# A change to a kernel

A Trainium2 kernel in raw Bass. Each change is traced through the code before it is run; then its result is given, and at the end why.

## The inputs

The reference program's inputs, by name, type and shape:

~~~text
x: float32 [16, 128, 128]
ctx_2048: float32 [16, 128, 256]
itok_Bx1_68_817: int32 [16, 1]
mask_BxS2_if0: int32 [16, 128]
L0_xattn_b: float32 [128]
L0_ffn_Wr: float32 [8, 128]
L0_ffn_Wqkv: float32 [8, 128, 384]
L0_ffn_Wo: float32 [8, 128, 128]
L1_xattn_W_in: float32 [128, 128]
L1_xattn_b_in: float32 [128]
L1_xattn_g_res: float32 [128]
L1_xattn_g_init: float32 [256]
L1_ffn_q_nw: float32 [255, 128]
L1_ffn_q_nb: float32 [255]
L1_ffn_q_w1: float32 [256, 128, 16]
L1_ffn_q_b1: float32 [256, 16]
L1_ffn_q_w2: float32 [256, 16, 128]
L1_ffn_q_b2: float32 [256, 128]
L1_ffn_k_nw: float32 [255, 128]
L1_ffn_k_nb: float32 [255]
L1_ffn_k_w1: float32 [256, 128, 16]
L1_ffn_k_b1: float32 [256, 16]
L1_ffn_k_w2: float32 [256, 16, 128]
L1_ffn_k_b2: float32 [256, 128]
L1_ffn_v_nw: float32 [255, 128]
L1_ffn_v_nb: float32 [255]
L1_ffn_v_w1: float32 [256, 128, 16]
L1_ffn_v_b1: float32 [256, 16]
L1_ffn_v_w2: float32 [256, 16, 128]
L1_ffn_v_b2: float32 [256, 128]
L1_ffn_f_nw: float32 [255, 128]
L1_ffn_f_nb: float32 [255]
L1_ffn_f_w1: float32 [256, 128, 16]
L1_ffn_f_b1: float32 [256, 16]
L1_ffn_f_w2: float32 [256, 16, 128]
L1_ffn_f_b2: float32 [256, 128]
L2_xattn_Wq: float32 [128, 1024]
L2_xattn_Wkv: float32 [256, 2048]
L2_xattn_null_kv: float32 [2, 64]
L2_xattn_Wout: float32 [1024, 128]
L2_xattn_ln_scale: float32 [128]
L2_xattn_ln_bias: float32 [128]
L2_ffn_router_w: float32 [16, 128]
L2_ffn_bias: float32 [16]
L2_ffn_gate_w: float32 [16, 128, 128]
L2_ffn_up_w: float32 [16, 128, 128]
L2_ffn_down_w: float32 [16, 128, 128]
L2_ffn_sh_gate_w: float32 [128, 256]
L2_ffn_sh_up_w: float32 [128, 256]
L2_ffn_sh_down_w: float32 [256, 128]
L3_xattn_w_qkv: float32 [384, 128]
L3_xattn_w_proj: float32 [128, 128]
L3_xattn_b_proj: float32 [128]
L3_ffn_gate_w: float32 [8, 128]
L3_ffn_w1: float32 [8, 512, 128]
L3_ffn_b1: float32 [8, 512]
L3_ffn_w2: float32 [8, 128, 512]
L3_ffn_b2: float32 [8, 128]
~~~

## The kernel

This version passes the check below. Parts that the changes do not touch are left out, as marked.

~~~python
from contextlib import ExitStack, contextmanager
import numpy as np
import concourse.bass as bass
from concourse import mybir
F32 = mybir.dt.float32
I32 = mybir.dt.int32
U32 = mybir.dt.uint32
ALU = mybir.AluOpType
ACT = mybir.ActivationFunctionType
AX = mybir.AxisListType
P = 128
B = 16
T = 128
D = 128
CTX = 256
LANES = 2
LN_EPS = 1e-5
NEG = -1e30
ROPE_HALF, ROPE_N, ROPE_BASE = 32, 64, 10000.0
E0, K0 = 8, 16
NODES, LEAVES, LW = 255, 256, 16
LOGP = -0.001
# ... lines 23 to 52 left out
class Phase:
    def __init__(self, nc, name):
        self.nc, self.name, self.ctx, self.sems = nc, name, ExitStack(), []
    def sb(self, name, shape, dt=F32):
        return self.ctx.enter_context(self.nc.sbuf_tensor(f"{self.name}_{name}", shape, dt))
    def ps(self, name, shape):
        return self.ctx.enter_context(self.nc.psum_tensor(f"{self.name}_{name}", shape, F32))
# ... lines 60 to 63 left out
    def close(self):
        self.nc.clear_and_free_semaphores(self.sems)
        self.nc.all_engine_barrier()
        self.ctx.close()
@contextmanager
def phase(nc, name):
    ph = Phase(nc, name)
    yield ph
    ph.close()
class Steps:
    def __init__(self, eng, sem):
        self.eng, self.sem, self.n = eng, sem, 0
    def __call__(self, ins):
        self.n += 1
# ... lines 78 to 86 stand in the diff
    ve, vo = S.stats[:, :, 2], S.stats[:, :, 5]
    step(v.tensor_tensor(S.mean[:, :], me, mo, ALU.add))
    step(v.tensor_tensor(S.dif[:, :], me, mo, ALU.subtract))
    step(v.tensor_scalar(S.mean[:, :], S.mean[:, :], 0.5, None, ALU.mult))
    step(v.tensor_tensor(S.var[:, :], ve, vo, ALU.add))
    step(v.scalar_tensor_tensor(out=S.dif[:, :], in0=S.dif[:, :], scalar=0.25, in1=S.dif[:, :],
                                op0=ALU.mult, op1=ALU.mult))
    step(v.scalar_tensor_tensor(out=S.var[:, :], in0=S.var[:, :], scalar=1.0 / D, in1=S.dif[:, :],
                                op0=ALU.mult, op1=ALU.add))
# ... lines 96 to 99 left out
def skewed(eng, first, second, body_starts=None):
# ... lines 101 to 106 left out
    with eng.Fori(0, B // LANES - 1) as i:
# ... lines 108 to 120 left out
        ins = v.tensor_tensor(xn_all[:, part, :], S.x[:, part, :], S.mean[:, part].unsqueeze(2).broadcast_to(shape), ALU.subtract)
# ... lines 122 to 129 left out
        ins = v.bn_stats(S.stats[:, b, :], S.x[:, b, :])
# ... lines 131 to 133 left out
def small_head_attention(nc, S, name, own_keys, seq_len=None, bias=None, weights=None, context=None, contextT=None):
    HEADS, DH = 16, 8
    SETS = 2 if own_keys else 1
    HPC = 512 // (SETS * P)
    CHUNKS = HEADS // HPC
    with phase(nc, name) as ph:
        lanes = range(LANES)
        xn_all = ph.sb("xn_all", [P, B, D])
# ... lines 142 to 147 left out
        probs = [ph.sb(f"probs{l}", [P, HEADS, SETS, P]) for l in lanes]
        probsT = [ph.sb(f"probsT{l}", [P, HEADS, SETS, P]) for l in lanes]
        vals = [ph.sb(f"vals{l}", [P, SETS, HEADS, DH + 1]) for l in lanes]
# ... lines 151 to 153 left out
        psA = [ph.ps(f"psA{l}", [P, 1024]) for l in lanes]
        psB = [ph.ps(f"psB{l}", [P, 512]) for l in lanes]
        psO = [ph.ps(f"psO{l}", [P, 512]) for l in lanes]
        dve_step = ph.sem("dve_step")
        stats_done, pow_ready, vals_ready, normed = (ph.sem(n) for n in ("stats_done", "pow_ready", "vals_ready", "normed"))
        (xn_ready, xnT_ready, q_ready, keys_ready, scores_ready, shifted, exp_ready, turned, probsT_ready, out_ready) = (
            [ph.sem(f"{n}{l}") for l in lanes] for n in (
                "xn_ready", "xnT_ready", "q_ready", "keys_ready", "scores_ready", "shifted", "exp_ready", "turned",
                "probsT_ready", "out_ready"))
# ... lines 163 to 175 left out
        with nc.Block() as block:
# ... lines 177 to 209 left out
            def _(v):
# ... lines 211 to 222 left out
                def shift(c):
                    def stage(j, l):
# ... lines 225 to 227 left out
                        v.wait_ge(scores_ready[l], 1 + j * CHUNKS + c + 1)
                        if own_keys:
                            step(v.tensor_reduce(mx[l][:, heads], ps, AX.XY, ALU.max))
                            v.tensor_tensor(pr, ps, mx[l][:, heads].unsqueeze(2).unsqueeze(3)
                                            .broadcast_to([P, HPC, SETS, P]), ALU.subtract).then_inc(shifted[l], 1)
# ... lines 233 to 238 left out
                def divided(j, l):
                    b = j * LANES + l
                    ov = psO[l][:, 0:HEADS * (DH + 1)].rearrange("p (h d) -> p h d", d=DH + 1)
                    v.wait_ge(out_ready[l], 1 + j + 1)
# ... lines 243 to 264 left out
            def _(a):
                a.wait_ge(vals_ready, 2)
                def turned_x(j, l):
                    b = j * LANES + l
                    a.wait_ge(out_ready[l], 1 + j)
                    a.activation(vals[l][:, 0, :, 0:DH],
                                 S.ctx[:, bass.ds(b, 1), P:2 * P].rearrange("p o (h d) -> p (o h) d", d=DH), ACT.Copy)
                    a.wait_ge(xnT_ready[l], 1 + j + 1)
                    if not own_keys:
                        a.activation(qT[l][:, :], psB[l][:, 0:T], ACT.Copy, scale=DH ** -0.5).then_inc(q_ready[l], 1)
                    else:
                        a.activation(xnT[l][:, :], psB[l][:, 0:T], ACT.Copy).then_inc(xnT_sb_ready[l], 1)
                def qkv(j, l):
                    a.wait_ge(qkv_ready[l], j + 1)
                    a.activation(keys[l][:, 1, :], psA[l][:, T:2 * T], ACT.Copy)
                    a.activation(qT[l][:, :], psA[l][:, 0:T], ACT.Copy, scale=DH ** -0.5)
                    a.activation(vals[l][:, 1, :, 0:DH],
                                 psA[l][:, 2 * T:3 * T].rearrange("p (h d) -> p h d", d=DH), ACT.Copy).then_inc(q_ready[l], 1)
                def exp_and_turned(c):
                    def stage(j, l):
                        if 2 <= c <= CHUNKS + 1:
                            a.wait_ge(turned[l], j * CHUNKS + c - 1)
                            a.activation(probsT[l][:, (c - 2) * HPC:(c - 1) * HPC, :, :].rearrange("p j s k -> p (j s k)"),
                                         psB[l][:, :], ACT.Copy).then_inc(probsT_ready[l], 1)
                        if c < CHUNKS:
                            pr = probs[l][:, c * HPC:(c + 1) * HPC, :, :]
                            a.wait_ge(shifted[l], j * CHUNKS + c + 1)
                            if own_keys:
                                a.activation(pr, pr, ACT.Exp).then_inc(exp_ready[l], 1)
                            else:
                                for h in range(c * HPC, (c + 1) * HPC):
                                    row = probs[l][:, h, 0, :]
                                    ins = a.activation(row, row, ACT.Exp, bias=mx[l][:, h:h + 1])
                                ins.then_inc(exp_ready[l], 1)
                    return stage
                def turned_o(j, l):
                    a.wait_ge(oT_ready[l], j + 1)
                    a.activation(oT[l][:, :], psB[l][:, 0:T], ACT.Copy).then_inc(oT_sb_ready[l], 1)
                if own_keys:
                    skewed(a, [turned_x, qkv, nothing] + [exp_and_turned(c) for c in range(5)],
# ... lines 305 to 309 left out
            def _(t):
                for l in lanes:
                    t.sem_inc(xnT_ready[l], 1)
                    t.sem_inc(out_ready[l], 1)
                    t.sem_inc(scores_ready[l], 1)
                def turn_x(j, l):
                    t.wait_ge(xn_ready[l], j + 1)
                    t.transpose(psB[l][:, 0:T], xn[l][:, :], S.ident).then_inc(xnT_ready[l], 1)
                def qkv(j, l):
                    t.wait_ge(xnT_sb_ready[l], j + 1)
                    t.matmul(psA[l][:, 0:T], weights["wqT"], xnT[l][:, :], start=True, stop=True)
                    t.matmul(psA[l][:, T:2 * T], weights["wkT"], xnT[l][:, :], start=True, stop=True)
                    t.matmul(psA[l][:, 2 * T:3 * T], xnT[l][:, :], weights["wvT"], start=True,
# ... lines 323 to 328 stand in the diff
                                t.wait_ge(shifted[l], j * CHUNKS + c - 1)
                            for k in range(HPC):
                                mm = t.matmul(psA[l][:, bank(c)].rearrange("p (j n) -> p j n", j=HPC)[:, k, :],
# ... lines 332 to 354 stand in the diff
                    t.transpose(psB[l][:, 0:T], osb[l][:, :, :].rearrange("p h d -> p (h d)"),
                                S.ident).then_inc(oT_ready[l], 1)
                def project(j, l):
                    t.wait_ge(oT_sb_ready[l], j + 1)
                    t.matmul(psO[l][:, 0:D], oT[l][:, :], weights["wprojT"], start=True,
# ... lines 360 to 365 left out
def expert_choice_attention(nc, S, name, ins):
    W3 = 3 * D
    WIDE = 4
    G = B * E0 * K0
    with phase(nc, name) as ph:
        lanes = range(WIDE)
        wr = ph.sb("wr", [P, E0])
        wqkv = ph.sb("wqkv", [P, E0, W3])
        wswap = ph.sb("wswap", [P, E0, 2, ROPE_N])
        wo = ph.sb("wo", [P, E0, D])
        n1 = ph.sb("n1", [P, B, D])
        gates = ph.sb("gates", [P, B, 1 + E0])
# ... lines 378 to 383 left out
        taken = ph.sb("taken", [P, G])
        pick = [ph.sb(f"pick{l}", [P, P]) for l in lanes]
        pickT = [ph.sb(f"pickT{l}", [P, P]) for l in lanes]
        xn = [ph.sb(f"xn{l}", [P, D]) for l in lanes]
        cols = ph.sb("cols", [P, B, 1 + E0])
        gathT = ph.sb("gathT", [P, E0, B, K0])
        cosg = ph.sb("cosg", [ROPE_N, E0, B, K0])
        sing = ph.sb("sing", [ROPE_N, E0, B, K0])
        QT = ph.sb("QT", [P, E0, B, K0])
        KT = ph.sb("KT", [P, E0, B, K0])
        VT = ph.sb("VT", [P, E0, B, K0])
        QS = ph.sb("QS", [ROPE_N, E0, B, K0])
        KS = ph.sb("KS", [ROPE_N, E0, B, K0])
        AVT = ph.sb("AVT", [P, E0, B, K0])
        OUTT = ph.sb("OUTT", [P, E0, B, K0])
        q1 = [ph.sb(f"q1{l}", [P, P]) for l in lanes]
# ... lines 400 to 406 stand in the diff
        dve_step, act_step = ph.sem("dve_step"), ph.sem("act_step")
        stats_done, pow_ready, w_loaded = ph.sem("stats_done"), ph.sem("pow_ready"), ph.sem("w_loaded")
        xn_ready, xnT_ready, xnT_sb, logits_ready = (ph.sem(n) for n in ("xn_ready", "xnT_ready", "xnT_sb", "logits_ready"))
# ... lines 410 to 414 left out
        with nc.Block() as block:
# ... lines 416 to 425 left out
            def _(v):
                step = Steps(v, dve_step)
                layer_norm_coefficients(v, step, S, stats_done, pow_ready)
                step(v.tensor_copy(gates[:, :, 0], S.iota_col.broadcast_to([P, B])))
                normalized(v, step, S, n1, pow_ready, normed, 1)
                v.wait_ge(normed, 1)
                with v.Fori(0, B // WIDE) as i:
# ... lines 433 to 440 left out
                    for l in lanes:
                        b = i * WIDE + l
                        v.wait_ge(logits_ready, b + 1)
                        v.tensor_copy(gates[:, b, 1:1 + E0], ps[2 * l + 1][:, 0:E0]).then_inc(logits_sb, 1)
# ... lines 445 to 448 left out
                v.tensor_copy(left[:, :].rearrange("p (b e) -> p b e", e=E0), gv).then_inc(gates_ready, 1)
# ... lines 450 to 457 left out
                v.tensor_tensor(spread[:, :].rearrange("p (c k) -> p c k", k=K0),
                                top_f[:, :].unsqueeze(1).broadcast_to([P, P, K0]),
                                S.ident.unsqueeze(2).broadcast_to([P, P, K0]), ALU.mult).then_inc(spread_ready, 1)
# ... lines 461 to 487 left out
        with nc.Block() as block:
            @block.vector
            def _(v):
# ... lines 491 to 509 left out
                v.wait_ge(qkv_sb, 2 * E0)
# ... lines 511 to 516 left out
            def _(a):
                for e in range(E0):
# ... lines 519 to 522 left out
                    a.activation(VT[:, e, :, :].rearrange("p b k -> p (b k)"), p4[1][:, 0:256], ACT.Copy).then_inc(qkv_sb, 1)
                    a.wait_ge(qkv_mm, 2 * e + 2)
                    a.activation(QS[:, e, :, :].rearrange("p b k -> p (b k)"), p4[2][0:ROPE_N, 0:256], ACT.Copy)
                    a.activation(KS[:, e, :, :].rearrange("p b k -> p (b k)"), p4[2][0:ROPE_N, 256:512],
                                 ACT.Copy).then_inc(qkv_sb, 1)
            @block.tensor
            def _(t):
                with t.Fori(0, B // WIDE) as i:
                    for l in lanes:
# ... lines 532 to 536 left out
                        t.matmul(ps[2 * l + 1][0:ROPE_N, 0:P], S.cos, pick[l][:, :], start=True, stop=True)
                        t.matmul(ps[2 * l + 1][0:ROPE_N, P:2 * P], S.sin, pick[l][:, :], start=True,
                                 stop=True).then_inc(gath_ready, 1)
                t.wait_ge(gath_free, 1 + B)
                for e in range(E0):
# ... lines 542 to 550 left out
        q1_ready, s_ready, p_shift, p_exp, p_ready, p_turned, pT_ready, av_ready, av_sb = (
            ph.sem(n) for n in ("q1_ready", "s_ready", "p_shift", "p_exp", "p_ready", "p_turned", "pT_ready", "av_ready", "av_sb"))
        v_turned, vv_ready, out_mm, out_sb = ph.sem("v_turned"), ph.sem("vv_ready"), ph.sem("out_mm"), ph.sem("out_sb")
        o1_ready, o_turned, o2_ready, scat_ready = (ph.sem(n) for n in ("o1_ready", "o_turned", "o2_ready", "scat_ready"))
        dve_step3, o0_ready = ph.sem("dve_step3"), ph.sem("o0_ready")
        with nc.Block() as block:
            def rows_of(X, b):
                return X[:, :, b, :]
# ... lines 559 to 586 stand in the diff
                    step.restart()
                    for l in lanes:
                        b = i * WIDE + l
                        v.tensor_scalar(pickT[l][:, :], S.iota_row, cols[:, b, 0:1], None, ALU.is_equal).then_inc(o1_ready, 1)
# ... lines 591 to 597 left out
            def _(g):
                with g.Fori(0, B // WIDE) as i:
# ... lines 600 to 604 left out
                g.wait_ge(out_sb, E0)
                with g.Fori(0, B // WIDE) as i:
# ... lines 607 to 611 left out
            def _(a):
                a.sem_inc(av_sb, 1)
                with a.Fori(0, B // WIDE) as i:
                    for l in lanes:
                        b = i * WIDE + l
                        a.wait_ge(v_turned, 1 + b + 1)
                        a.activation(vv[l][:, :], ps[2 * l + 1][:, 0:P], ACT.Copy).then_inc(vv_ready, 1)
                    for l in lanes:
                        b = i * WIDE + l
                        a.wait_ge(p_shift, b + 1)
                        a.activation(sc[l][:, :], sc[l][:, :], ACT.Exp, bias=st[l][:, 1:2],
                                     accum_out=st[l][:, 2:3]).then_inc(p_exp, 1)
                    for l in lanes:
                        b = i * WIDE + l
                        a.wait_ge(p_turned, b + 1)
                        a.activation(pT[l][:, :], ps[2 * l][:, 0:P], ACT.Copy).then_inc(pT_ready, 1)
                    for l in lanes:
                        b = i * WIDE + l
                        a.wait_ge(av_ready, b + 1)
                        a.activation(rows_of(AVT, b), ps[2 * l][:, 0:P].rearrange("p (e k) -> p e k", k=K0),
                                     ACT.Copy).then_inc(av_sb, 1)
                for e in range(E0):
                    a.wait_ge(out_mm, e + 1)
                    a.activation(OUTT[:, e, :, :].rearrange("p b k -> p (b k)"), ps[e][:, 0:256], ACT.Copy).then_inc(out_sb, 1)
                with a.Fori(0, B // WIDE) as i:
                    for l in lanes:
                        b = i * WIDE + l
                        a.wait_ge(o_turned, 1 + b + 1)
                        a.activation(vv[l][:, :], ps[2 * l][:, 0:P], ACT.Copy).then_inc(o2_ready, 1)
            @block.tensor
            def _(t):
                t.sem_inc(v_turned, 1)
                t.sem_inc(o_turned, 1)
                with t.Fori(0, B // WIDE) as i:
                    t.wait_ge(av_sb, 1 + i * WIDE)
                    for l in lanes:
                        b = i * WIDE + l
                        t.wait_ge(q1_ready, b + 1)
                        t.matmul(ps[2 * l][:, 0:P], q1[l][:, :], rows_of(KT, b), start=True, stop=True).then_inc(s_ready, 1)
                        t.transpose(ps[2 * l + 1][:, 0:P], v1[l][:, :], S.ident).then_inc(v_turned, 1)
                    for l in lanes:
                        t.wait_ge(p_ready, i * WIDE + l + 1)
                        t.transpose(ps[2 * l][:, 0:P], sc[l][:, :], S.ident).then_inc(p_turned, 1)
# ... lines 655 to 662 left out
                t.wait_ge(out_sb, E0)
                with t.Fori(0, B // WIDE) as i:
                    for l in lanes:
                        t.wait_ge(o0_ready, i * WIDE + l + 1)
                        t.transpose(ps[2 * l][:, 0:P], v1[l][:, :], S.ident).then_inc(o_turned, 1)
# ... lines 668 to 671 left out
def patch_depool(nc, S, name, ins):
    RMS_EPS = 1e-5
    dt = float(-np.log(-np.expm1(LOGP)))
    WIDE = 4
    with phase(nc, name) as ph:
        lanes = range(WIDE)
        w_in = ph.sb("w_in", [P, D])
        b_in, g_res, g_init = ph.sb("b_in", [P, D]), ph.sb("g_res", [P, D]), ph.sb("g_init", [P, D])
        len_i = ph.sb("len_i", [P, B], I32)
        len_f = ph.sb("len_f", [P, B])
        ends = ph.sb("ends", [P, B])
        ends_neg = ph.sb("ends_neg", [P, B])
        squares = ph.sb("squares", [P, B, CTX])
        ctx_ms = ph.sb("ctx_ms", [P, B])
# ... lines 686 to 691 stand in the diff
        hT = [ph.sb(f"hT{l}", [P, T]) for l in lanes]
        hit = [ph.sb(f"hit{l}", [P, T]) for l in lanes]
        marked = [ph.sb(f"marked{l}", [P, P]) for l in lanes]
        mark = [ph.sb(f"mark{l}", [P, 1]) for l in lanes]
        plug = [ph.sb(f"plug{l}", [P, T]) for l in lanes]
        s = [ph.sb(f"s{l}", [P, D]) for l in lanes]
        psA, psB = ([ph.ps(f"{n}{l}", [P, 512]) for l in lanes] for n in ("psA", "psB"))
        dve_step, act_step, stats_done, pow_ready, loaded, lens_mm, sq_done, ctx_pow, ms_ready, rms_ready = (
            ph.sem(n) for n in ("dve_step", "act_step", "stats_done", "pow_ready", "loaded", "lens_mm", "sq_done",
                                "ctx_pow", "ms_ready", "rms_ready"))
        hit_ready, mark_ready, marked_ready, plug_mm, plug_ready, u_ready, s_mm, s_ready, h_ready, h_turned, hT_ready, sum_ready = (
            ph.sem(n) for n in ("hit_ready", "mark_ready", "marked_ready", "plug_mm", "plug_ready", "u_ready", "s_mm",
                                "s_ready", "h_ready", "h_turned", "hT_ready", "sum_ready"))
        xn_done, xsq_ready, batch_ready = (ph.sem(n) for n in ("xn_done", "xsq_ready", "batch_ready"))
        lens_ready, ctx_ms_ready = ph.sem("lens_ready"), ph.sem("ctx_ms_ready")
        with nc.Block() as block:
            @block.sync
            def _(sp):
                sp.dma_start(w_in[:, :], ins["L1_W_inT"]).then_inc(loaded, 16)
                sp.dma_start(b_in[:, :], ins["L1_xattn_b_in"].partition_broadcast(P)).then_inc(loaded, 16)
                sp.dma_start(g_res[:, :], ins["L1_xattn_g_res"].partition_broadcast(P)).then_inc(loaded, 16)
                sp.dma_start(g_init[:, :], ins["L1_xattn_g_init"][0:D].partition_broadcast(P)).then_inc(loaded, 16)
                sp.dma_start(len_i[:, :], ins["patch_lensT"]).then_inc(loaded, 16)
            @block.gpsimd
            def _(g):
                inverse_roots(g, S, stats_done, pow_ready)
                g.wait_ge(ctx_ms_ready, 1)
# ... lines 719 to 736 stand in the diff
                v.wait_ge(lens_mm, 1)
                step(v.tensor_scalar(ends[:, :], psA[0][:, 0:B], -1.0, None, ALU.add))
# ... lines 739 to 756 stand in the diff
                        b = i * WIDE + l
                        v.tensor_scalar(hit[l][:, :], S.iota_row, ends[:, bass.ds(b, 1)], None, ALU.is_equal).then_inc(hit_ready, 1)
# ... lines 759 to 780 stand in the diff
            def _(t):
                t.wait_ge(lens_ready, 1)
                t.matmul(psA[0][:, 0:B], S.upto, len_f[:, :], start=True, stop=True).then_inc(lens_mm, 1)
                t.wait_ge(batch_ready, 1)
                with t.Fori(0, B // WIDE) as i:
                    for l in lanes:
# ... lines 787 to 789 left out
                        t.matmul(psB[l][:, 0:D], S.decay, u_all[:, b, :], start=True, stop=True).then_inc(s_mm, 1)
                        t.matmul(psA[l][:, 0:1], hit[l][:, :], S.ones[:, 0:1], start=True, stop=True).then_inc(mark_ready, 1)
                    for l in lanes:
                        b = i * WIDE + l
                        t.wait_ge(s_ready, b + 1)
                        t.transpose(psB[l][:, 0:T], h[l][:, :], S.ident).then_inc(h_turned, 1)
                        t.wait_ge(marked_ready, b + 1)
                        t.matmul(psA[l][:, 0:T], marked[l][:, :], S.upto, start=True, stop=True).then_inc(plug_mm, 1)
                    for l in lanes:
                        b = i * WIDE + l
                        t.wait_ge(hT_ready, b + 1)
                        t.wait_ge(plug_ready, b + 1)
                        t.matmul(psA[l][:, 0:D], hT[l][:, :], w_in[:, :], start=True, stop=False)
                        t.matmul(psA[l][:, 0:D], plug[l][:, :], s[l][:, :], start=False, stop=True).then_inc(sum_ready, 1)
# ... lines 804 to 806 left out
def tree_routes(nc, S, name, nets, first_net, stream, leaves, node_w, node_b, gathers):
    G = 4
    with phase(nc, name) as ph:
# ... lines 810 to 817 left out
        dve_step, pool_step, loaded, x_ready, turned, xT_ready, logits_ready, leaves_ready = (
            ph.sem(n) for n in ("dve_step", "pool_step", "loaded", "x_ready", "turned", "xT_ready", "logits_ready",
                                "leaves_ready"))
        with nc.Block() as block:
# ... lines 822 to 830 left out
            def _(v):
# ... lines 832 to 838 left out
                def turned_rows(i):
                    for k in range(G):
                        v.wait_ge(turned, i * G + k + 1)
# ... lines 842 to 892 left out
            def _(t):
                t.wait_ge(loaded, 32)
                with t.Fori(0, B // G) as i:
# ... lines 896 to 898 left out
                    for k in range(G):
                        t.wait_ge(xT_ready, i * G + k + 1)
                        for n0 in range(0, nets, 2):
                            m = min(2, nets - n0)
                            at = 512 * (n0 // 2)
                            mm = t.matmul(ps[k][:, at:at + m * NODES], xT[k][:, :],
# ... lines 905 to 986 left out
def tree_attention(nc, S, name, xn3, gathers):
    with phase(nc, name) as ph:
        lanes = range(LANES)
# ... lines 990 to 996 left out
        st = [ph.sb(f"st{l}", [P, 4]) for l in lanes]
# ... lines 998 to 1000 left out
        qk_turned, qkT_ready, s_mm, shifted, p_exp, p_turned, pT_ready, att_mm = (
            ph.sem(n) for n in ("qk_turned", "qkT_ready", "s_mm", "shifted", "p_exp", "p_turned", "pT_ready", "att_mm"))
        with nc.Block() as block:
# ... lines 1004 to 1055 left out
            def _(a):
                def exps(i):
                    for l in lanes:
                        a.wait_ge(shifted, i * LANES + l + 1)
                        a.activation(pr[l][:, :], ps[4 + l][:, 0:T], ACT.Exp, bias=st[l][:, 1:2], scale=float(D) ** -0.5,
                                     accum_out=st[l][:, 2:3]).then_inc(p_exp, 1)
# ... lines 1062 to 1076 left out
            def _(t):
# ... lines 1078 to 1094 left out
                def iteration(i, before):
                    for m in range(N):
# ... lines 1097 to 1099 left out
                        for c in range(LW):
                            if c % 4 == 0:
                                t.wait_ge(diag_ready, (i * N + m) * (LW // 4) + c // 4 + 1)
                            mm = t.matmul(ps[m % 2][:, 0:D], diag[m % 2][:, c, :], slots[m][:, W2 + c * D:W2 + (c + 1) * D],
# ... lines 1104 to 1192 left out
def wide_head_attention(nc, S, name, ins):
    HEADS, DH = 16, 64
    EPS = 1e-6
    NCH = HEADS * DH // P
    HPC = 4
    CHUNKS = HEADS // HPC
    scale = DH ** -0.5
    with phase(nc, name) as ph:
        lanes = range(LANES)
# ... lines 1202 to 1211 left out
        xn_all = ph.sb("xn_all", [P, B, D])
# ... lines 1213 to 1217 left out
        vals = [ph.sb(f"vals{l}", [P, NCH, 2 * P]) for l in lanes]
        probs = [ph.sb(f"probs{l}", [P, HEADS, P]) for l in lanes]
        probsT = [ph.sb(f"probsT{l}", [P, HEADS, P]) for l in lanes]
# ... lines 1221 to 1223 left out
        st = [ph.sb(f"st{l}", [P, 6]) for l in lanes]
# ... lines 1225 to 1227 left out
        psA = [ph.ps(f"psA{l}", [P, 1024]) for l in lanes]
        psB = [ph.ps(f"psB{l}", [P, 512]) for l in lanes]
        psO = [ph.ps(f"psO{l}", [P, 512]) for l in lanes]
# ... lines 1231 to 1242 left out
        with nc.Block() as block:
# ... lines 1244 to 1393 left out
            def _(t):
# ... lines 1395 to 1432 left out
                def chunk(c):
                    def stage(j, l):
# ... lines 1435 to 1445 left out
                        if 2 <= c <= CHUNKS + 1:
# ... lines 1447 to 1449 left out
                            for k in range(HPC):
                                mm = t.transpose(psB[l][:, k * P:(k + 1) * P], probs[l][:, (c - 2) * HPC + k, :], S.ident)
                            mm.then_inc(turned[l], 1)
                        if c >= 3:
# ... lines 1454 to 1459 left out
                            for pair in (2 * (c - 3), 2 * (c - 3) + 1):
                                for k in range(2):
                                    mm = t.matmul(psO[l][:, pair % 4 * T:pair % 4 * T + T], vals[l][:, pair, k * P:(k + 1) * P],
# ... lines 1463 to 1480 left out
def normed_rows_and_logits(nc, S, ph, name, experts, w, w_dram, xT_all, logits):
    WIDE = 4
    with phase(nc, name) as pn:
        lanes = range(WIDE)
        xn_all = pn.sb("xn_all", [P, B, D])
# ... lines 1486 to 1488 left out
        normed, dve_step, stats_done, pow_ready, loaded, xn_ready, turned, xT_ready, xT_kept, logits_mm, logits_kept = (
# ... lines 1490 to 1548 left out
        ins = v.tensor_tensor(above[:, :, e, e:n], vals[:, :, e:n], mine.broadcast_to([P, B, n - e]), ALU.is_gt)
# ... lines 1550 to 1552 left out
def grouped_mixture(nc, S, name, ins):
    E, F, GROUPS, TOP_GROUPS, TOP, SHARED, SCALE = 16, 128, 4, 2, 4, 2, 2.5
    ALL = E + SHARED
    PER = E // GROUPS
    G = 4
    with phase(nc, name) as ph:
# ... lines 1559 to 1573 left out
        with phase(nc, name + "_r") as pr:
# ... lines 1575 to 1581 left out
            with nc.Block() as block:
# ... lines 1583 to 1589 left out
                def _(v):
# ... lines 1591 to 1609 left out
                    mk, bs = (x[:, :, :].rearrange("p b (g c) -> p (b g) c", c=PER) for x in (masked, biased))
# ... lines 1611 to 1622 left out
        with phase(nc, name + "_e") as pe:
# ... lines 1624 to 1630 left out
            with nc.Block() as block:
# ... lines 1632 to 1664 left out
                def _(t):
                    t.wait_ge(weights_loaded, 96)
                    def project(i, e):
                        t.wait_ge(act_ready, 1 + i * ALL + e + 1)
                        t.wait_ge(y_added, 1 + i * ALL + e - 1) if e >= 2 else t.wait_ge(y_added, 1 + i * ALL)
                        for k in range(G):
                            mm = t.matmul(ps_y[e % 2][:, k, :], act[e % 2][:, k * T:(k + 1) * T], down[:, e, :],
# ... lines 1672 to 1682 left out
def top_two_mixture(nc, S, name, ins):
    E, HID, TOP = 8, 512, 2
    HC = HID // P
    G = 4
    with phase(nc, name) as ph:
# ... lines 1688 to 1754 left out
        with phase(nc, name + "_e") as pe:
# ... lines 1756 to 1759 left out
            with nc.Block() as block:
# ... lines 1761 to 1783 left out
                def _(t):
                    t.sem_inc(y_ready, 1)
                    def project(i, e):
                        t.wait_ge(act_ready, 1 + (i * E + e + 1) * HC)
                        t.wait_ge(y_added, 1 + i * E + e - 1) if e >= 2 else t.wait_ge(y_added, 1 + i * E)
                        for k in range(G):
                            for c in range(HC):
                                mm = t.matmul(ps_y[e % 2][:, k, :], act[e % 2][:, c, k * T:(k + 1) * T], w2[:, e, c, :],
                                              start=(c == 0), stop=(c == HC - 1))
                        mm.then_inc(y_ready, 1)
                    with t.Fori(0, B // G) as i:
                        rows = xT[:, bass.ds(i * G, G), :].rearrange("p b t -> p (b t)")
# ... lines 1796 to 1802 left out
def projected_attention(nc, S, name, ins):
    with phase(nc, name + "_w") as ph:
# ... lines 1805 to 1812 left out
                sp.dma_start(wprojT[:, :], ins["L3_w_projT"]).then_inc(loaded, 16)
                sp.dma_start(b_proj[:, :], ins["L3_xattn_b_proj"].partition_broadcast(P)).then_inc(loaded, 16)
                sp.wait_ge(loaded, 48)
# ... lines 1816 to 1822 stand in the diff
            return ctx.enter_context(nc.sbuf_tensor(name, shape, dt))
        S = Shared()
        S.x = sb("x", [P, B, D])
        S.ctx = sb("ctx", [P, B, CTX])
        S.ctxT = sb("ctxT", [P, 2, B, P])
        S.stats = sb("stats", [P, B, 6])
        S.mean, S.dif, S.var, S.rstd, S.mhalf = (sb(n, [P, B]) for n in ("mean", "dif", "var", "rstd", "mhalf"))
        consts = sb("consts", [P, width])
        def const(name):
            return consts[:, at[name][0]:at[name][1]]
        S.ident, S.iota_row, S.iota_col, S.upto, S.ones = (const(n) for n in ("ident", "iota_row", "iota_col", "upto", "ones"))
        S.headmask, S.cos, S.sin, S.sameexpert = (const(n) for n in ("headmask", "cos", "sin", "sameexpert"))
# ... lines 1835 to 1841 stand in the diff
                @block.sync
                def _(sp):
                    sp.dma_start(out.rearrange("b t d -> t b d"), S.x[:, :, :]).then_inc(stored, 16)
                    sp.wait_ge(stored, 16)
def load_inputs(nc, S, ins, consts):
    with phase(nc, "load") as ph:
        x_loaded, rest_loaded, step_sem, half_set = (ph.sem(n) for n in ("x_loaded", "rest_loaded", "dve_step", "half_set"))
        with nc.Block() as block:
            @block.sync
            def _(sp):
                sp.dma_start(S.x[:, :, :], ins["x"].rearrange("b t d -> t b d")).then_inc(x_loaded, 16)
# ... lines 1853 to 1866 stand in the diff
        lambda: expert_choice_attention(nc, S, "L0f", ins),
        lambda: patch_depool(nc, S, "L1x", ins),
        lambda: routed_trees(nc, S, "L1f", ins),
        lambda: wide_head_attention(nc, S, "L2x", ins),
        lambda: grouped_mixture(nc, S, "L2f", ins),
# ... lines 1872 to 1878 stand in the diff
    g = {k: np.asarray(v) for k, v in inputs.items()}
    f = {}
    f["x"] = c(g["x"])
    f["ctx"] = c(g["ctx_2048"])
    f["ctxT"] = c(g["ctx_2048"].transpose(2, 0, 1).reshape(2, P, B, T))
# ... lines 1884 to 1887 left out
    half = np.r_[ROPE_HALF:ROPE_N, 0:ROPE_HALF]
    f["L0_ffn_Wswap"] = c(np.stack([g["L0_ffn_Wqkv"][:, :, half], g["L0_ffn_Wqkv"][:, :, D + half]], 2))
# ... lines 1890 to 1894 left out
    f["L1_ffn_nw3"] = c(np.concatenate([g[f"L1_ffn_{n}_nw"] for n in "qkv"]).T)
    f["L1_ffn_nb3"] = c(np.concatenate([g[f"L1_ffn_{n}_nb"] for n in "qkv"]))
    f["L1_ffn_nwf"] = c(g["L1_ffn_f_nw"].T)
    f["L1_ffn_nbf"] = c(g["L1_ffn_f_nb"])
    f["leaf_table"] = c(np.concatenate([np.concatenate([
# ... lines 1900 to 1920 left out
    arrays, ins = {}, {}
    for name, a in lay_out(inputs).items():
        arrays[f"in_{name}"] = a
        ins[name] = nc.dram_tensor(f"in_{name}", a.shape, mybir.dt.from_np(a.dtype), kind="ExternalInput").ap()
# ... lines 1925 to 1928 left out
~~~

## The check

Each version is built for the chip and then run in the instruction-level simulator with its race detector on. The run must end, and the outputs must be finite and agree with the reference within bounds. A version can fail by a data race, a semaphore race, a deadlock, NaN or inf, wrong values, a read of memory that it has not written, or a refusal by the build. The simulator fills memory that was never written with NaN and refuses most reads of bytes that still belong to an earlier tile.

## Change 1, to the kernel above

~~~diff
--- before.py
+++ after.py
@@ -78,9 +78,12 @@
         ins.then_inc(self.sem, 1)
         self.eng.wait_ge(self.sem, self.n)
     def restart(self):
-        self.eng.sem_clear(self.sem)
-        self.n = 0
+        if True:
+            self.eng.sem_clear(self.sem)
+            self.n = 0
 class Shared:
+    pass
+def norm_coefficients(g, v, pw, S, step, w, eps, ddof1=False):
     pass
 def layer_norm_coefficients(v, step, S, stats_done, pow_ready):
     me, mo = S.stats[:, :, 1], S.stats[:, :, 4]
@@ -323,6 +326,23 @@
                              stop=True).then_inc(qkv_ready[l], 1)
                 def chunk(c):
                     def stage(j, l):
+                        if c >= 3:
+                            if c == CHUNKS + 2:
+                                t.wait_ge(probsT_ready[l], j * CHUNKS + CHUNKS)
+                            for h in range((c - 3) * HPC, (c - 2) * HPC):
+                                for s in range(SETS):
+                                    mm = t.matmul(psO[l][:, h * (DH + 1):(h + 1) * (DH + 1)], probsT[l][:, h, s, :],
+                                                  vals[l][:, s, h, :], start=(s == 0), stop=(s == SETS - 1))
+                            if c == CHUNKS + 2:
+                                mm.then_inc(out_ready[l], 1)
+                        if 2 <= c <= CHUNKS + 1:
+                            t.wait_ge(exp_ready[l], j * CHUNKS + c - 1)
+                            if c > 2:
+                                t.wait_ge(probsT_ready[l], j * CHUNKS + c - 2)
+                            for n in range(4):
+                                h, s = (c - 2) * HPC + n // SETS, n % SETS
+                                mm = t.transpose(psB[l][:, n * P:(n + 1) * P], probs[l][:, h, s, :], S.ident)
+                            mm.then_inc(turned[l], 1)
                         if c < CHUNKS:
                             t.wait_ge(keys_ready[l], j * 4 + c * HPC // 4 + 1)
                             if c > 1:
@@ -332,23 +352,6 @@
                                               qmask[l][:, c * HPC + k, :], keys[l][:, :, :].rearrange("p s k -> p (s k)"),
                                               start=True, stop=True)
                             mm.then_inc(scores_ready[l], 1)
-                        if 2 <= c <= CHUNKS + 1:
-                            t.wait_ge(exp_ready[l], j * CHUNKS + c - 1)
-                            if c > 2:
-                                t.wait_ge(probsT_ready[l], j * CHUNKS + c - 2)
-                            for n in range(4):
-                                h, s = (c - 2) * HPC + n // SETS, n % SETS
-                                mm = t.transpose(psB[l][:, n * P:(n + 1) * P], probs[l][:, h, s, :], S.ident)
-                            mm.then_inc(turned[l], 1)
-                        if c >= 3:
-                            if c == CHUNKS + 2:
-                                t.wait_ge(probsT_ready[l], j * CHUNKS + CHUNKS)
-                            for h in range((c - 3) * HPC, (c - 2) * HPC):
-                                for s in range(SETS):
-                                    mm = t.matmul(psO[l][:, h * (DH + 1):(h + 1) * (DH + 1)], probsT[l][:, h, s, :],
-                                                  vals[l][:, s, h, :], start=(s == 0), stop=(s == SETS - 1))
-                            if c == CHUNKS + 2:
-                                mm.then_inc(out_ready[l], 1)
                     return stage
                 def turn_o(j, l):
                     t.wait_ge(o_sb_ready[l], j + 1)
@@ -400,7 +403,8 @@
         v1 = [ph.sb(f"v1{l}", [P, P]) for l in lanes]
         vv = [ph.sb(f"vv{l}", [P, P]) for l in lanes]
         sc = [ph.sb(f"sc{l}", [P, P]) for l in lanes]
-        mk = [ph.sb(f"mk{l}", [P, P]) for l in lanes]
+        masks = ph.sb("masks", [P, B, P])
+        own, own_gate = ph.sb("own", [P, B, E0]), ph.sb("own_gate", [P, B])
         pT = [ph.sb(f"pT{l}", [P, P]) for l in lanes]
         st = [ph.sb(f"st{l}", [P, 4]) for l in lanes]
         ps = [ph.ps(f"ps{n}", [P, 512]) for n in range(8)]
@@ -559,28 +563,26 @@
             @block.vector
             def _(v):
                 step = Steps(v, dve_step3)
+                step(v.tensor_tensor(masks[:, :, :], taken[:, :].rearrange("p (b t) -> p b t", b=B),
+                                     cols[:, :, 0:1].broadcast_to([P, B, P]), ALU.is_le))
+                step(v.tensor_tensor(masks[:, :, :], masks[:, :, :], S.sameexpert.unsqueeze(1).broadcast_to([P, B, P]), ALU.mult))
+                step(v.tensor_scalar(masks[:, :, :], masks[:, :, :], -1.0, -NEG, ALU.add, ALU.mult))
+                step(v.tensor_tensor(own[:, :, :], cols[:, :, 1:1 + E0], S.expertmask.unsqueeze(1).broadcast_to([P, B, E0]), ALU.mult))
+                step(v.tensor_reduce(own_gate[:, :], own[:, :, :], AX.X, ALU.add))
                 with v.Fori(0, B // WIDE) as i:
                     step.restart()
                     for l in lanes:
                         b = i * WIDE + l
-                        step(v.scalar_tensor_tensor(out=mk[l][:, :], in0=taken[:, bass.ds(b * P, P)],
-                                                    scalar=cols[:, b, 0:1], in1=S.sameexpert,
-                                                    op0=ALU.is_le, op1=ALU.mult))
-                        step(v.tensor_scalar(mk[l][:, :], mk[l][:, :], -1.0, -NEG, ALU.add, ALU.mult))
-                        step(v.tensor_tensor(pick[l][:, 0:E0], cols[:, b, 1:1 + E0], S.expertmask, ALU.mult))
-                        step(v.tensor_reduce(st[l][:, 3:4], pick[l][:, 0:E0], AX.X, ALU.add))
-                    for l in lanes:
-                        b = i * WIDE + l
                         v.wait_ge(s_ready, b + 1)
                         step(v.scalar_tensor_tensor(out=sc[l][:, :], in0=ps[2 * l][:, 0:P], scalar=float(D) ** -0.5,
-                                                    in1=mk[l][:, :], op0=ALU.mult, op1=ALU.add))
+                                                    in1=masks[:, b, :], op0=ALU.mult, op1=ALU.add))
                         step(v.tensor_reduce(st[l][:, 0:1], sc[l][:, :], AX.X, ALU.max))
                         v.tensor_scalar(st[l][:, 1:2], st[l][:, 0:1], -1.0, None, ALU.mult).then_inc(p_shift, 1)
                     for l in lanes:
                         b = i * WIDE + l
                         v.wait_ge(p_exp, b + 1)
                         step(v.reciprocal(st[l][:, 0:1], st[l][:, 2:3]))
-                        v.tensor_scalar(sc[l][:, :], sc[l][:, :], st[l][:, 0:1], st[l][:, 3:4],
+                        v.tensor_scalar(sc[l][:, :], sc[l][:, :], st[l][:, 0:1], own_gate[:, bass.ds(b, 1)],
                                         ALU.mult, ALU.mult).then_inc(p_ready, 1)
                 step.restart()
                 with v.Fori(0, B // WIDE) as i:
@@ -686,6 +688,7 @@
         ctx_rms = ph.sb("ctx_rms", [P, B])
         xn_all = ph.sb("xn_all", [P, B, D])
         xsq = ph.sb("xsq", [P, B, D])
+        xb = ph.sb("xb", [P, B, D])
         ms, rms = ph.sb("ms", [P, B]), ph.sb("rms", [P, B])
         u_all = ph.sb("u_all", [P, B, D])
         h = [ph.sb(f"h{l}", [P, D]) for l in lanes]
@@ -719,18 +722,32 @@
                 g.tensor_tensor(ctx_rms[:, :], ctx_ms[:, :], S.mhalf[:, :], ALU.pow).then_inc(ctx_pow, 1)
                 g.wait_ge(ms_ready, 1)
                 g.tensor_tensor(rms[:, :], ms[:, :], S.mhalf[:, :], ALU.pow).then_inc(rms_ready, 1)
+                g.wait_ge(ctx_pow, 1)
+                g.tensor_tensor(u_all[:, :, :], S.ctx[:, :, 0:D], ctx_rms[:, :].unsqueeze(2).broadcast_to([P, B, D]),
+                                ALU.mult).then_inc(u_ready, 1)
             @block.scalar
             def _(a):
-                a.activation(squares[:, :, :], S.ctx[:, :, :], ACT.Square).then_inc(sq_done, 1)
+                for b in range(B):
+                    ins = a.activation(squares[:, b, :], S.ctx[:, b, :], ACT.Square, accum_out=ctx_ms[:, b:b + 1])
+                ins.then_inc(sq_done, 1)
                 a.wait_ge(xn_done, 1)
-                a.activation(xsq[:, :, :], xn_all[:, :, :], ACT.Square).then_inc(xsq_ready, 1)
+                for b in range(B):
+                    ins = a.activation(xsq[:, b, :], xn_all[:, b, :], ACT.Square, accum_out=ms[:, b:b + 1])
+                ins.then_inc(xsq_ready, 1)
+                with a.Fori(0, B // WIDE) as i:
+                    for l in lanes:
+                        a.wait_ge(s_mm, i * WIDE + l + 1)
+                        a.activation(s[l][:, :], psB[l][:, 0:D], ACT.Copy,
+                                     scale=float(1.0 / dt * (dt * np.exp(LOGP)))).then_inc(s_ready, 1)
+                    for l in lanes:
+                        a.wait_ge(h_turned, i * WIDE + l + 1)
+                        a.activation(hT[l][:, :], psB[l][:, 0:T], ACT.Copy).then_inc(hT_ready, 1)
             @block.vector
             def _(v):
                 step = Steps(v, dve_step)
                 layer_norm_coefficients(v, step, S, stats_done, pow_ready)
                 normalized(v, step, S, xn_all, pow_ready, xn_done, 1)
                 v.wait_ge(sq_done, 1)
-                step(v.tensor_reduce(ctx_ms[:, :], squares[:, :, :], AX.X, ALU.add))
                 v.tensor_scalar(ctx_ms[:, :], ctx_ms[:, :], 1.0 / CTX, RMS_EPS, ALU.mult, ALU.add).then_inc(ctx_ms_ready, 1)
                 v.wait_ge(loaded, 80)
                 v.tensor_copy(len_f[:, :], len_i[:, :]).then_inc(lens_ready, 1)
@@ -739,18 +756,14 @@
                 step(v.tensor_scalar(ends_neg[:, :], ends[:, :], 0.0, float(T), ALU.is_lt, ALU.mult))
                 step(v.tensor_tensor(ends[:, :], ends[:, :], ends_neg[:, :], ALU.add))
                 v.wait_ge(xsq_ready, 1)
-                step(v.tensor_reduce(ms[:, :], xsq[:, :, :], AX.X, ALU.add))
                 v.tensor_scalar(ms[:, :], ms[:, :], 1.0 / D, RMS_EPS, ALU.mult, ALU.add).then_inc(ms_ready, 1)
-                v.wait_ge(ctx_pow, 1)
-                step(v.tensor_tensor(u_all[:, :, :], S.ctx[:, :, 0:D], ctx_rms[:, :].unsqueeze(2).broadcast_to([P, B, D]), ALU.mult))
-                step(v.scalar_tensor_tensor(out=u_all[:, :, :], in0=u_all[:, :, :], scalar=float(1.0 / dt * (dt * np.exp(LOGP))),
-                                            in1=g_init[:, :].unsqueeze(1).broadcast_to([P, B, D]), op0=ALU.mult, op1=ALU.mult))
                 v.wait_ge(rms_ready, 1)
                 step(v.tensor_tensor(xn_all[:, :, :], xn_all[:, :, :], rms[:, :].unsqueeze(2).broadcast_to([P, B, D]), ALU.mult))
                 step(v.tensor_tensor(xn_all[:, :, :], xn_all[:, :, :], g_res[:, :].unsqueeze(1).broadcast_to([P, B, D]), ALU.mult))
-                v.tensor_tensor(xsq[:, :, :], S.x[:, :, :], b_in[:, :].unsqueeze(1).broadcast_to([P, B, D]),
-                                ALU.add).then_inc(batch_ready, 1)
-                v.wait_ge(batch_ready, 1)
+                step(v.tensor_tensor(xb[:, :, :], S.x[:, :, :], b_in[:, :].unsqueeze(1).broadcast_to([P, B, D]), ALU.add))
+                v.wait_ge(u_ready, 1)
+                v.tensor_tensor(u_all[:, :, :], u_all[:, :, :], g_init[:, :].unsqueeze(1).broadcast_to([P, B, D]),
+                                ALU.mult).then_inc(batch_ready, 1)
                 with v.Fori(0, B // WIDE) as i:
                     step.restart()
                     for l in lanes:
@@ -759,22 +772,18 @@
                         v.tensor_copy(h[l][:, :], xn_all[:, b, :]).then_inc(h_ready, 1)
                     for l in lanes:
                         b = i * WIDE + l
-                        v.wait_ge(s_mm, b + 1)
-                        v.tensor_copy(s[l][:, :], psB[l][:, 0:D]).then_inc(s_ready, 1)
                         v.wait_ge(mark_ready, b + 1)
                         step(v.tensor_scalar(mark[l][:, :], psA[l][:, 0:1], 1.0, None, ALU.min))
                         v.tensor_scalar(marked[l][:, :], S.ones, mark[l][:, 0:1], None, ALU.mult).then_inc(marked_ready, 1)
                     for l in lanes:
                         b = i * WIDE + l
-                        v.wait_ge(h_turned, b + 1)
-                        v.tensor_copy(hT[l][:, :], psB[l][:, 0:T]).then_inc(hT_ready, 1)
                         v.wait_ge(plug_mm, b + 1)
                         step(v.tensor_scalar(plug[l][:, :], psA[l][:, 0:T], -1.0, 0.0, ALU.add, ALU.max))
                         v.tensor_scalar(plug[l][:, :], plug[l][:, :], S.iota_col, None, ALU.is_equal).then_inc(plug_ready, 1)
                     for l in lanes:
                         b = i * WIDE + l
                         v.wait_ge(sum_ready, b + 1)
-                        step(v.tensor_tensor(S.x[:, b, :], xsq[:, b, :], psA[l][:, 0:D], ALU.add))
+                        step(v.tensor_tensor(S.x[:, b, :], xb[:, b, :], psA[l][:, 0:D], ALU.add))
                 step.restart()
                 all_statistics(v, step, S)
             @block.tensor
@@ -1816,7 +1825,7 @@
         small_head_attention(nc, S, name, True, weights={
             "wqT": wqkvT[:, 0:D], "wkT": wqkvT[:, D:2 * D], "wvT": wqkvT[:, 2 * D:3 * D],
             "wprojT": wprojT[:, :], "b_proj": b_proj[:, :]})
-def build(nc, ins, out):
+def build(nc, ins, out, upto=99):
     at, width = constant_offsets()
     with ExitStack() as ctx:
         def sb(name, shape, dt=F32):
@@ -1835,7 +1844,7 @@
         S.expertmask, S.decay, S.pairhead = (const(n) for n in ("expertmask", "decay", "pairhead"))
         S.iota256 = consts[:, at["iota_row"][0]:at["iota_row2"][1]]
         load_inputs(nc, S, ins, consts)
-        all_stages(nc, S, ins)
+        PHASES(nc, S, ins, upto)
         with phase(nc, "store") as ph:
             stored = ph.sem("stored")
             with nc.Block() as block:
@@ -1853,14 +1862,17 @@
                 sp.dma_start(consts[:, :], ins["consts"]).then_inc(rest_loaded, 16)
                 sp.dma_start(S.ctxT[:, 0, :, :], ins["ctxT"][0]).then_inc(rest_loaded, 16)
                 sp.dma_start(S.ctx[:, :, P:CTX], ins["ctx"][:, :, P:CTX].rearrange("b t d -> t b d")).then_inc(rest_loaded, 16)
-                sp.wait_ge(rest_loaded, 48)
+                if START: sp.dma_start(S.ctxT[:, 1, :, :], ins["ctxT"][1]).then_inc(rest_loaded, 16)
+                if START: sp.dma_start(S.ctx[:, :, 0:P], ins["ctx"][:, :, 0:P].rearrange("b t d -> t b d")).then_inc(rest_loaded, 16)
+                sp.wait_ge(rest_loaded, 80 if START else 48)
             @block.vector
             def _(v):
                 v.memset(S.mhalf[:, :], -0.5).then_inc(half_set, 1)
                 v.wait_ge(x_loaded, 16)
                 v.wait_ge(half_set, 1)
                 all_statistics(v, Steps(v, step_sem), S)
-def all_stages(nc, S, ins):
+START, STOP = 0, 99
+def PHASES(nc, S, ins, upto):
     stages = [
         lambda: small_head_attention(nc, S, "L0x", False, seq_len=ins["seq_len"], bias=ins["L0_xattn_b"],
                                      context=ins["ctx"], contextT=ins["ctxT"]),
@@ -1872,7 +1884,7 @@
         lambda: projected_attention(nc, S, "L3x", ins),
         lambda: top_two_mixture(nc, S, "L3f", ins),
     ]
-    for stage in stages:
+    for stage in stages[START:STOP + 1]:
         stage()
 def lay_out(inputs):
     c = np.ascontiguousarray
~~~

### Trace

**1. Inventory, in the diff's order.**
- `Steps.restart`: the body is wrapped in `if True:`. An empty `norm_coefficients` is added.
- `small_head_attention`, tensor `chunk(c)`: three parts are reversed, from scores, transposes, value matmuls to value matmuls, transposes, scores. Touches `psO`, `probsT`, `psB`, `psA` and `probsT_ready`, `exp_ready`, `shifted`, `keys_ready`.
- `expert_choice_attention`: `mk` becomes `masks` [P, 16, 128], with new `own` and `own_gate`, all computed before the loop.
- `patch_depool`: new `xb`; squares use `accum_out` into `ctx_ms` and `ms`; the `u_all` product moves to gpsimd, incrementing `u_ready`; the `s` and `hT` copies move to scalar, with a scale on `s`.
- `build`, `load_inputs`, `PHASES`: `START, STOP = 0, 99` and a stage slice.

**2. `restart` and the stage slice.** `if True:` runs the same clear. `stages[0:100]` runs every stage, and `START` is 0, so `80 if START else 48` is 48 for three DMAs of 16. `upto` is unused. The order of execution is unaltered.

**3. The chunk stages: shapes.** For `L0x`, `own_keys` is False: SETS = 1, HPC = 512 // 128 = 4, CHUNKS = 4, and c reaches 6. For `L3x`, SETS = 2, HPC = 2, CHUNKS = 8, and c reaches 10.

**4. Who writes `probsT`.** Scalar stage c does `a.wait_ge(turned[l], j * CHUNKS + c - 1)`, copies `psB[l]` into heads `(c - 2) * HPC` to `(c - 1) * HPC`, and increments `probsT_ready[l]`. So chunk m has landed when `probsT_ready[l]` is at least j·CHUNKS + m + 1.

**5. Who reads it, before the change.** Value matmuls in stage c read chunk c - 3 and therefore need j·CHUNKS + c - 2. That was exactly the transpose part's `if c > 2: t.wait_ge(probsT_ready[l], j * CHUNKS + c - 2)`, which came first on the tensor queue. At c = CHUNKS + 2 there are no transposes, which is why the matmul part carries its own wait for that stage.

**6. After the change, does any wait stand before the matmuls?** By hand for `L0x`, j = 0, lane l:
- c = 2: transposes of heads 0–3 wait for `exp_ready` 1, then increment `turned` to 1. `c > 2` is false, so no `probsT_ready` wait. Scores chunk 2 follow, with `keys_ready` 3 and `shifted` 1.
- c = 3: the matmuls of heads 0–3 come first, reading `probsT[l][:, 0:4]`. They need `probsT_ready` 1, and no wait for it has been issued. It comes just after them, in the transpose part.
- c = 4: matmuls of heads 4–7 need 2; the last wait issued was for 1.
- c = 5: matmuls of heads 8–11 need 3; the last was for 2.
- c = 6: own wait for 4, so heads 12–15 are covered.

Middle trip j = 3: at c = 4 the need is 14 and the last wait was for 13. Last trip j = 7: at c = 5 the need is 31 and the last wait was for 30. In `L3x` the same holds for c = 3 to 9.

**7. Could another wait order the copy transitively?** The copy of chunk c - 3 can start only after the tensor's own transposes of stage c - 1 increment `turned`. A useful wait must therefore come after those transposes on the tensor queue.
- The same lane's scores part of stage c - 1 waits for `keys_ready`, and for `shifted` at j·CHUNKS + c - 2. `shifted` is incremented by vector after `scores_ready` of chunk c - 3, and the printed vector code does not wait on that copy. `keys_ready` guards the keys and masks; its increment lines are left out, but it counts key or mask groups prepared ahead of the scores.
- The other lane's stage may lie between. The body of `skewed` is left out. Its `exp_ready`, `probsT_ready` and `oT_sb_ready` waits are for scalar work of that lane's earlier stages. With both engines walking alternating stages, such scalar work precedes this lane's copy of stage c - 1, so it proves nothing about that copy.

The suspicion stays open: the read has no ordering after the write for c = 3, 4, 5.

**8. Does tensor queue order help?** No. The copy is on ScalarE and the matmul on TensorE. The Trainium skill's overview says the engines run in parallel and synchronize only through semaphores. In the first trip those bytes may also be unwritten, so NaN is a possible consequence. Later trips would get the values of the same lane's previous trip. The race exists on either view.

**9. The rest of the reversal.** Transposes still wait before rewriting `psB`, so the copy out of that bank is guarded. Deadlock: stage c transposes need `exp_ready` c - 1, from chunk c - 2, whose scores were issued two stages earlier; no cycle appears. Each `psO` head range is written by one chunk with `start=(s == 0)`, so accumulation stays right.

**10. `masks` and `own_gate`.** `taken` and `cols` are not written in this block's printed vector code; whatever filled them ran in earlier blocks. Each of the five new instructions goes through `step`, so each waits before the next. `(mask - 1) * 1e30` gives 0 or -1e30, as before. `own_gate[:, bass.ds(b, 1)]` is a [P, 1] SBUF scalar sharing fp32 with the other. `masks` adds 8 KiB and drops 2 KiB of `mk`; the printed large tensors (ten of 8 KiB, `wqkv` 12 KiB, shared `x`, `ctx`, `ctxT` 40 KiB) leave room, though the full total cannot be formed.

**11. `patch_depool` sums and `u_all`.** `accum_out=ctx_ms[:, b:b + 1]` covers all 16 columns before `sq_done`; ScalarE's queue is strict FIFO per the Trainium skill's PSUM page, and the increment is on the last one. Vector scales `ctx_ms` after `sq_done`, and gpsimd waits `ctx_ms_ready`. Gpsimd then waits on `ctx_pow` before reading `ctx_rms`, all operands in SBUF. Vector waits `u_ready` 1 before its in-place product, and `batch_ready` follows.

**12. The moved copies.** `s` is linear in `u_all`, so the constant may move to the copy. Scalar waits `s_mm`, then `s_ready` gates the transpose into `psB`; `hT_ready` gates the sum matmuls and so the next trip's `psB` write. The next `s` write waits for an `s_mm` issued after the previous sum matmuls, and matmuls complete in program order. `xb` is written under `step` before the loop; `batch_ready` no longer has a vector wait, but `xb` is already waited for.

**13. Weighing.** The only fault found is in the first stage run: value matmuls read `probsT` chunk c - 3 before the wait that covers its copy. It is present in every trip. Stale or unwritten values could follow from it, but the race detector should meet the unordered ScalarE write and TensorE read first. The forecast is a data race.

Verdict before the run: it fails with a data race (chance of passing: 3 in 100).

### Result

The version read memory that it had not written, or went out of bounds.

~~~text
RuntimeError: Attempt to read data for sbuf tensor L0x_probsT0 (id: 31) accessed memory that's uninitialized
~~~

## Trying a fix

Step 6 found this fault: `L0x_probsT0` is `probsT[0]` in the `L0x` phase, read by the value matmuls of `c = 3` before any wait for `probsT_ready[0]` at 1. A repair must put the wait for `c - 2` before every value matmul.

~~~diff
--- before.py
+++ after.py
@@ -328,6 +328,5 @@
                     def stage(j, l):
                         if c >= 3:
-                            if c == CHUNKS + 2:
-                                t.wait_ge(probsT_ready[l], j * CHUNKS + CHUNKS)
+                            t.wait_ge(probsT_ready[l], j * CHUNKS + c - 2)
                             for h in range((c - 3) * HPC, (c - 2) * HPC):
                                 for s in range(SETS):
~~~

The wait now covers the copy of chunk `c - 3` for every `c` from 3 on; at `c = CHUNKS + 2` it equals the old count. The copy needs only `turned` from stage `c - 1`, already issued, so no deadlock appears. The later wait before the transposes repeats the same count harmlessly. The remaining risk is a fault in `patch_depool` or `masks` that this one hid, or the left-out guard of `psO`; both seem small. Chance of passing: 89 in 100.

The patched version passed the check.

The run confirms that a wait for `c - 2` ahead of the value matmuls closes the read and that no second fault fails the check; the patched version was not run on a chip. The patch cures the fault and keeps the reversed parts. It gives up only the unsafe overlap of matmuls with the copy, and leaves the transposes' wait redundant. "The copy needs only `turned`" is too narrow: it also stands behind earlier work in ScalarE's queue.

## Why change 1 failed

The deciding rule is that a semaphore must order ScalarE's write before TensorE's read, from the Trainium skill's overview; the check itself refuses a read of unwritten bytes. Before the change, the transposes' own wait came ahead of the value matmuls and protected them too. A chip would be harmed: the matmul could take stale or arbitrary values.

The trace in hindsight. Steps 4 to 8 reach the real cause, and their counts hold. Step 13 goes wrong: "the race detector should meet the unordered ScalarE write and TensorE read first". No printed line ranks the race detector above the refusal of unwritten memory. Step 8 had already said the bytes "may also be unwritten", but named only NaN as a possible consequence in the first trip, though the check lists such a read as a failure of its own. In trip 0 the copy is the only printed writer of `probsT`, so an early read has no older data to find.

Step 10 miscounts: "ten of 8 KiB" leaves out `n1` and `taken`, so twelve such tensors are printed besides `masks`; this does not bear on the failure.

No second fault was named, and the patched version showed none.

To carry over. When parts of a pipelined stage are reordered on one engine, check whether a wait in one part also covered a read in another. If that read is of a buffer with no writer before the first trip, weigh an unwritten read alongside a data race.
